# A change to a kernel

A Trainium2 kernel in raw Bass. Each change is traced through the code before it is run; then its result is given, and at the end why.

## The inputs

The reference program's inputs, by name, type and shape:

~~~text
L0_attn_hidden_states: float32 [1, 2048, 512]
L0_attn_q_w: float32 [512, 512]
L0_attn_q_b: float32 [512]
L0_attn_k_w: float32 [512, 512]
L0_attn_k_b: float32 [512]
L0_attn_v_w: float32 [512, 512]
L0_attn_v_b: float32 [512]
L0_attn_o_w: float32 [512, 512]
L0_attn_o_b: float32 [512]
L0_ffn_sw1: float32 [256, 512]
L0_ffn_swg: float32 [256, 512]
L0_ffn_sw2: float32 [512, 256]
L0_ffn_rw1: float32 [16, 256, 128]
L0_ffn_rwg: float32 [16, 256, 128]
L0_ffn_rw2: float32 [16, 128, 256]
L0_ffn_Wg: float32 [16, 512]
L0_ffn_Wdown: float32 [128, 512]
L0_ffn_Wup: float32 [512, 128]
L0_ffn_biases: float32 [16]
L1_attn_w_qkv: float32 [512, 1536]
L1_attn_w_out: float32 [512, 512]
L1_attn_q_gamma: float32 [32]
L1_attn_k_gamma: float32 [32]
L1_ffn_w_router: float32 [512]
L1_ffn_wq: float32 [512, 2048]
L1_ffn_bq: float32 [2048]
L1_ffn_wk: float32 [512, 1024]
L1_ffn_bk: float32 [1024]
L1_ffn_wv: float32 [512, 1024]
L1_ffn_bv: float32 [1024]
L1_ffn_wo: float32 [2048, 512]
L1_ffn_w_gate: float32 [512, 2048]
L1_ffn_w_up: float32 [512, 2048]
L1_ffn_w_down: float32 [2048, 512]
L1_ffn_ln1_w: float32 [512]
L1_ffn_ln2_w: float32 [512]
~~~

## The kernel

This version passes the check below. Parts that the changes do not touch are left out, as marked.

~~~python
from contextlib import ExitStack
import numpy as np
import concourse.bass as bass
from concourse import mybir
P = 128
F32 = mybir.dt.float32
F32R = mybir.dt.float32r
BF16 = mybir.dt.bfloat16
U32 = mybir.dt.uint32
I32 = mybir.dt.int32
ALU = mybir.AluOpType
ACT = mybir.ActivationFunctionType
# ... lines 13 to 15 left out
NT = T // P
NC = D // P
TB = 512
NB = T // TB
BT = TB // P
# ... lines 21 to 36 left out
        self.eng, self.sem, self.n = eng, sem, 0
# ... lines 38 to 57 left out
    def sb(self, name, shape, dt=F32):
        return self.stack.enter_context(self.nc.sbuf_tensor(self.tag + name, shape, dt))
# ... lines 60 to 63 left out
def stage_constants(nc, G, first_loads):
    zeroed, made, blocks = G.sem("const_zeroed"), G.sem("const_made"), G.sem("const_blocks")
    with nc.Block() as block:
# ... lines 67 to 70 left out
        def _(pool):
            pool.memset(G.ident[:, :], 0.0)
# ... lines 73 to 76 left out
            pool.affine_select(out=G.ident[:, :], in_=G.ident[:, :], compare_op=ALU.not_equal, fill=1.0,
# ... lines 78 to 85 left out
        def _(dve):
            dve.memset(G.headmask[:, :], 0.0).then_inc(blocks, 1)
            dve.memset(G.ones[:, :], 1.0)
            dve.memset(G.ksb[:, :, :], 0.0)
# ... lines 90 to 93 left out
            dve.tensor_copy(G.identb[:, :], G.ident[:, :])
            dve.tensor_copy(G.identr[:, :], G.ident[:, :]).then_inc(blocks, 1)
            dve.wait_ge(blocks, 2)
class SplitWeights:
    def __init__(self, G, M, tag, jobs, cols=1024, ring=2, stage=None, first=0, held=0):
        self.ring, self.first, self.held = ring, first, held
# ... lines 100 to 102 left out
        for hi, lo, src in jobs:
            chunks, n = src.shape[1], src.shape[2]
            step = max(1, min(chunks, cols // n))
            for c in range(0, chunks, step):
# ... lines 107 to 110 left out
    def at(self, n):
        return self.stage[:, (n + self.first) % self.ring, 0:self.pieces[n][0].shape[1]]
    def load(self, queue, first=0, end=None):
        for n in range(first, len(self.pieces) if end is None else end):
# ... lines 115 to 119 left out
    def high(self, act, first=0, end=None):
        for n in range(first, len(self.pieces) if end is None else end):
# ... lines 122 to 125 left out
    def low(self, dve, first=0, end=None):
        for n in range(first, len(self.pieces) if end is None else end):
# ... lines 128 to 136 left out
def stage_keys(nc, G, I, S, weights):
# ... lines 138 to 149 left out
    G.wt_out = G.sem("kv_wtout")
# ... lines 151 to 156 left out
    with ExitStack() as stack:
        M = Memory(nc, stack, "kv_")
# ... lines 159 to 169 left out
        def eT(b):
            return X[0:EXPERTS, b * BT, :]
        def wT(b):
            return X[0:EXPERTS, b * BT + 1, :]
# ... lines 174 to 200 left out
        def _(pe):
            def transposes(t):
# ... lines 203 to 205 left out
                for c in range(NC):
                    last = pe.transpose(pss[XT[t % 2]][:, c * P:(c + 1) * P],
                                        xn[:, t % RING, c * P:(c + 1) * P], G.ident[:, :])
# ... lines 209 to 224 left out
            def logits(b):
                if b >= 1:
                    pe.wait_ge(p1, b)
                pe.wait_ge(lo_ready, (b + 1) * BT)
# ... lines 229 to 243 left out
            for t in range(NT):
# ... lines 245 to 259 left out
                if t == GATES:
                    pe.wait_ge(p1, NB)
                    for n in range(NT):
                        cols = slice((n % BT) * P, (n % BT + 1) * P)
                        last = pe.transpose(pss[SMALL][:, n * EXPERTS:(n + 1) * EXPERTS], eT(n // BT)[:, cols],
                                            G.ident[0:EXPERTS, 0:EXPERTS])
                    last.then_inc(ez_mm, 1)
                if TURNED <= t:
                    b = t - TURNED
                    if b < NB:
                        pe.wait_ge(gate_done, 1)
                        wait(pe, wt_sb, b)
                        for k in range(BT):
                            last = pe.transpose(pss[SMALL][0:EXPERTS, k * P:(k + 1) * P], gw[:, b * BT + k, :], G.ident[:, :])
# ... lines 274 to 276 left out
        def _(act):
# ... lines 278 to 291 left out
            def features(t):
# ... lines 293 to 297 left out
                act.activation(ke[:, t % 2, :], ke[:, t % 2, :], ACT.Exp, scale=-1.0).then_inc(e_ready, 1)
# ... lines 299 to 311 left out
            for t in range(NT):
# ... lines 313 to 324 left out
                if t % 2 == 1 and t // 2 < NB:
                    b = t // 2
                    act.wait_ge(logit_ready, b + 1)
                    act.activation(eT(b), pss[SMALL][0:EXPERTS, :], ACT.Exp, scale=-1.0).then_inc(p1, 1)
# ... lines 329 to 430 left out
        G.sum_of = sum_of
def wait(eng, sem, value):
    if not isinstance(value, int) or value > 0:
# ... lines 434 to 439 left out
def stage_experts(nc, G, I, S):
# ... lines 441 to 449 left out
    with ExitStack() as stack:
        M = Memory(nc, stack, "ex_")
# ... lines 452 to 462 left out
        G.acc = acc
# ... lines 464 to 486 left out
        def _(pe):
# ... lines 488 to 496 left out
            def gates(i, k):
# ... lines 498 to 501 left out
                if isinstance(i, int) and i == 0 and k < U:
                    pe.wait_ge(xl_lo, b + 1)
                if isinstance(i, int) and i == 0 and k == 0:
# ... lines 505 to 512 left out
            def downs(i, k, first, last):
# ... lines 514 to 517 left out
                mm3(pe, acc[b][:, :], [(w(par, 2 * HID + half * P), (hh[:, s, :], hl[:, s, :]))],
                    start=first and 0 <= k < U and half == 0, stop=last and k >= U and half == 1,
# ... lines 520 to 522 left out
            def body(i, first, last):
                for k in range(2 * U):
# ... lines 525 to 527 left out
                    if not (first and k < LATE):
                        downs(i, k - LATE, first, last)
# ... lines 530 to 533 left out
        def _(act):
# ... lines 535 to 558 left out
            def body(i, first, last):
# ... lines 560 to 569 left out
        def _(pool):
# ... lines 571 to 581 left out
            def body(i, first, last):
# ... lines 583 to 588 left out
        def _(dve):
            for g in range(NC):
                dve.tensor_tensor(G.kvb[:, g, :], G.sum_of(g)[:, 0:P], G.headmask[:, :], ALU.mult)
            for g in range(NC):
                last = dve.tensor_tensor(G.ksb[:, g, :], G.headmask[:, 0:P:HD],
# ... lines 594 to 616 left out
            def body(i, first, last):
# ... lines 618 to 624 left out
def stage_attend0(nc, G, I):
# ... lines 626 to 629 left out
    G.u_mm = G.sem("o0_u_mm")
    acc_hi, acc_lo = G.sem("at_acc_hi"), G.sem("at_acc_lo")
    with ExitStack() as stack:
        M = Memory(nc, stack, "at_")
# ... lines 634 to 661 left out
        def _(pe):
            def turns():
                for g in range(NC):
                    last = pe.transpose(G.ps[TURN][:, g * P:(g + 1) * P], G.kvb[:, g, :], G.ident[:, :])
# ... lines 666 to 705 left out
            def spread(b, g):
# ... lines 707 to 709 left out
                elif g >= 2:
# ... lines 711 to 747 left out
        def _(act):
# ... lines 749 to 753 left out
            def features(b):
                for g in range(NC):
# ... lines 756 to 761 left out
                    act.activation(e[:, n % 2, :], e[:, n % 2, :], ACT.Exp, scale=-1.0).then_inc(e_done, 1)
# ... lines 763 to 774 left out
        def _(pool):
# ... lines 776 to 778 left out
            sums = G.ksb[:, :, :].rearrange("p (a b) j -> p a b j", b=2)
# ... lines 780 to 849 left out
def stage_output0(nc, G, I, S):
# ... lines 851 to 863 left out
    with ExitStack() as stack:
        M = Memory(nc, stack, "o0_")
# ... lines 866 to 973 left out
        def _(pe):
# ... lines 975 to 984 left out
            def output(t):
                b, k = t // BT, t % BT
# ... lines 987 to 1000 left out
            def transposes(t):
# ... lines 1002 to 1005 left out
                for c in range(NC):
                    last = pe.transpose(G.ps[6 + t % 2][:, c * P:(c + 1) * P], xn[:, t % RING, c * P:(c + 1) * P],
                                        G.ident[:, :])
# ... lines 1009 to 1017 left out
            for b in range(NB):
# ... lines 1019 to 1022 left out
                for k in range(BT):
                    t = b * BT + k
# ... lines 1025 to 1032 left out
        def _(act):
# ... lines 1034 to 1039 left out
            def highs(n):
                b, half = n // 2, n % 2
                act.wait_ge(h_done, n + 1)
                wait(act, o_mm, (b - 1) * BT)
# ... lines 1044 to 1082 left out
            for t in range(NT):
                b, k = t // BT, t % BT
# ... lines 1085 to 1102 left out
        def _(dve):
# ... lines 1104 to 1118 left out
            def total(t):
                dve.wait_ge(o_mm, t + 1)
                dve.wait_ge(xb_done, t + 1)
                dve.wait_ge(atl_done, (t // BT + 1) * NC)
# ... lines 1123 to 1150 left out
                dve.wait_ge(xn_ready, t + 1)
                wait(dve, sc_done, t)
                dve.scalar_tensor_tensor(weighed[:, :], xn[:, t % RING, :], 1.0, wr[:, :], ALU.mult, ALU.mult,
                                         accum_out=G.score[:, t:t + 1]).then_inc(sc_done, 1)
            gated(0)
            gated(1)
            attended(0, (0, 1))
            lows(0)
            attended(0, (2, 3))
            lows(1)
            gated(2)
            weights.low(dve, 0, QUERIES)
            lows(2)
            dve.memset(G.score[:, :], 0.0)
            for t in range(NT):
                b, k = t // BT, t % BT
                total(t)
                variance(t)
                if t >= 2:
                    low(t - 2)
                for n in halves_at(b, k):
                    gated(n)
                scales(t)
                if t >= 1:
                    score(t - 1)
                for n in halves_at(b, k):
                    lows(n)
                for n in pieces_at(b, k):
                    weights.low(dve, n, n + 1)
                attended(b + 1, groups_at(b, k))
            key_low(2)
            score(NT - 1)
            low(NT - 2)
            key_low(3)
            low(NT - 1)
            dve.wait_ge(kl_done, NC - POOLED)
            dve.wait_ge(sc_done, NT)
def stage_qkv(nc, G, I, S):
    names = ("q_mm", "k_mm", "v_mm", "sq", "ms", "sd", "rs", "sum", "t2", "y", "yt_mm", "hh", "hl", "v_sb", "link", "ones")
    q_mm, k_mm, v_mm, sq_done, ms_done, sd_done, rs_done, sum_done, t2_done, y_done, yt_mm, hh_done, hl_done, v_sb, link, ones_done = (
        G.sem("qkv_" + n) for n in names)
    first_in, score_mm, score_sb, score_out, vwh_done, vwl_done = (
        G.sem("qkv_" + n) for n in ("first_in", "score_mm", "score_sb", "score_out", "vwh", "vwl"))
    qk_out, v_out = ([G.lasting_sem(f"qkv_{n}{k}") for k in range(2)] for n in ("qk_out", "v_out"))
    G.qk_out, G.v_out = qk_out, v_out
    G.maxima_sems = [G.lasting_sem("l1_" + n) for n in ("a_mm", "a_red", "nm", "mh", "m", "mr_mm", "mr_sb")]
    a_mm, a_red, nm_done, mh_done, m_done, mr_mm, mr_sb = G.maxima_sems
# ... lines 1198 to 1204 stand in the diff
    MAXIMA = 5
    with ExitStack() as stack:
        M = Memory(nc, stack, "qkv_")
        assert nc.sbuf_base == G.acch_at
        M.sb("room", [P, 4, NC * D], F32R)
        w = {"k": (G.acch, G.accl), "v": (G.wql, G.wqh)}
        w["q"] = G.qw[:, 0, :], G.qw[:, 1, :]
        assert nc.sbuf_base == G.X_at
        M.sb("table_room", [P, 2, 2, NT, HD])
        tab = G.tab
        sq = M.sb("sq", [P, 2, D])
        ms, sd, rs = M.sb("ms", [P, 2, H0]), M.sb("sd", [P, 2, H0]), M.sb("rs", [P, 2, 2, H0])
        y, t1, t2 = (M.sb(n, [P, 2, D]) for n in ("y", "t1", "t2"))
        yh, yl = M.sb("yh", [P, 2, 2, NC, P], F32R), M.sb("yl", [P, 2, 2, NC, P], F32R)
        vs = M.sb("vs", [P, 2, H0, 2 * HD])
        mask = M.sb("mask", [P, BANK])
        scores = G.kvb[0:NT, 0, :]
        vbuf = [vs[:, t % 2, :, :] for t in range(NT - 1)] + [t1[:, :, :].rearrange("p k (h d) -> p (k h) d", d=2 * HD)]
        def value_bank(t):
            return 5 if t == 1 else 4
        def last_values(queue):
            queue.dma_start(S.v[:, :, NT - 1, :].rearrange("r p n -> p r n"),
                            vbuf[NT - 1].rearrange("p (r h) n -> p r (h n)", h=2)).then_inc(v_out[(NT - 1) % 2], 16)
        def store_heads(queue, t, k):
            for part, turned in enumerate((yh, yl)):
                queue.dma_start(S.qk[k, part, :, t * P:(t + 1) * P].rearrange("(g p) t -> p g t", p=P),
                                raw(turned[:, t % 2, k, :, :])).then_inc(qk_out[t % 2], 16)
        G.last_heads, G.last_values = store_heads, last_values
        G.clear_semaphores()
        block = stack.enter_context(nc.Block())
        @block.sync
        def _(sp):
            def first_pair(b):
                for k in range(2):
                    sp.wait_ge(qk_out[k], 64 * (2 * b + 2))
                cols = slice(b * TB, (b + 1) * TB)
                for dst, which in ((G.q0, 0), (G.k0, 1)):
                    for n, part in enumerate((0, which, 1 - which)):
                        sp.dma_start(raw(dst[n * HD:(n + 1) * HD, :, cols]),
                                     S.qk[which, part, 0:2 * HD, cols].rearrange("(h d) t -> d h t", h=2)
                                     ).then_inc(first_in, 16)
            def store_values(t):
                sp.wait_ge(v_sb, t + 1)
                sp.dma_start(S.v[:, :, t, :].rearrange("r p n -> p r n"),
                             vbuf[t].rearrange("p (r h) n -> p r (h n)", h=2)).then_inc(v_out[t % 2], 16)
            for t in range(NT):
                if t == NT - 1:
                    store_values(t - 1)
                if t < NT - 1:
                    sp.wait_ge(hl_done, 2 * (t + 1))
                    store_heads(sp, t, 0)
                    store_heads(sp, t, 1)
                if t == BT:
                    sp.wait_ge(score_sb, 1)
                    sp.dma_start(S.score.rearrange("(t p) -> t p", p=P), scores).then_inc(score_out, 16)
                if t in (0, 1):
# ... lines 1261 to 1267 stand in the diff
        @block.tensor
        def _(pe):
            def x(t, c):
                cols = slice(t * P, (t + 1) * P)
                return G.xTh[:, c, cols], G.xTl[:, c, cols]
            def product(t, n, bank):
                return mm3(pe, G.ps[bank], [(x(t, c), (w[n][0][:, c * D:(c + 1) * D], w[n][1][:, c * D:(c + 1) * D]))
                                            for c in range(NC)])
            def transposes(t):
                for k in range(2):
                    pe.wait_ge(y_done, 2 * t + k + 1)
                    wait(pe, hl_done, 2 * (t - 1) + k + 1)
                    if t == 0 and k == 1:
                        pe.wait_ge(score_sb, 1)
                    for g in range(NC):
                        last = pe.transpose(G.ps[6 + k][:, g * P:(g + 1) * P], y[:, k, g * P:(g + 1) * P], G.ident[:, :])
                    last.then_inc(yt_mm, 1)
            def queries(t):
                if t >= 2:
                    pe.wait_ge(sum_done, 2 * (t - 2) + 1)
                    product(t, "q", 2 * (t % 2)).then_inc(q_mm, 1)
            def keys(t):
                if t >= 2:
                    pe.wait_ge(sum_done, 2 * (t - 2) + 2)
                product(t, "k", 2 * (t % 2) + 1).then_inc(k_mm, 1)
            def maximum(n):
                u, kind, h = sequence[n][:3]
                bank = G.ps[MAXIMA]
                if kind == "chunk":
                    _, _, _, m, c, k0, k1 = sequence[n]
                    if n == 0:
                        pe.wait_ge(v_sb, 2)
                    if h == 0 and m == 0 and c == 0:
                        pe.wait_ge(first_in, 96 * (u + 1))
                    wait(pe, a_red, n)
                    qt = u * BT + m
                    pe.matmul(bank[:, 0:(k1 - k0) * P], G.q0[0:3 * HD, h, qt * P:(qt + 1) * P], G.k0[0:3 * HD, h, k0 * P:k1 * P],
                              start=True, stop=True).then_inc(a_mm, 1)
                else:
                    pe.wait_ge(a_red, n)
                    pe.wait_ge(m_done, 1)
                    for m in range(BT):
                        last = pe.matmul(bank[0:HD + 2, m * P:(m + 1) * P], G.mrow[:, m, 0:HD + 2], G.identr[:, :],
                                         start=True, stop=True)
                    last.then_inc(mr_mm, 1)
            def maxima(t, k):
# ... lines 1314 to 1325 left out
            pe.transpose(G.ps[7][0:NT, 0:P], G.score[:, :], G.ident[:, :]).then_inc(score_mm, 1)
# ... lines 1327 to 1346 left out
        def _(act):
# ... lines 1348 to 1354 left out
            def squares(t, k):
                if k == 1:
                    act.wait_ge(k_mm, t + 1)
                elif t >= 2:
# ... lines 1359 to 1366 left out
            def value(t):
# ... lines 1368 to 1370 left out
                elif t >= 2:
                    act.wait_ge(v_out[t % 2], 16 * (t // 2))
# ... lines 1373 to 1425 left out
        def _(dve):
# ... lines 1427 to 1460 left out
            def reduce(n):
                u, kind, h = sequence[n][:3]
                if kind == "rows":
                    return
                _, _, _, m, c, k0, k1 = sequence[n]
                width = (k1 - k0) * P
                dve.wait_ge(a_mm, n + 1)
                if k1 == u * BT + m + 1:
# ... lines 1469 to 1473 left out
                if n + 1 == plans[0].chunks:
                    negate()
            def negate():
                dve.wait_ge(a_red, plans[0].chunks)
# ... lines 1478 to 1485 left out
            def masks():
                dve.memset(mask[:, 0:BANK - P], 0.0)
                dve.memset(G.mx[:, :, :, :], NEG)
                dve.tensor_copy(mask[:, BANK - P:BANK], G.lower[:, :]).then_inc(mask_done, 1)
                dve.wait_ge(mask_done, 1)
                dve.tensor_copy(G.mrow[:, :, :].rearrange("p m n -> p (m n)"), mask[:, 0:BT * 2 * HD]).then_inc(mask_done, 1)
                dve.wait_ge(mask_done, 2)
            def maxima(t, k):
                for n in [n for at, n in made if at == t][k:k + 1]:
                    reduce(n)
            dve.wait_ge(G.tables, 4)
            turned(0, 0)
            for c in range(2):
                value_low(c)
            means(0)
            for c in range(2, NC):
                value_low(c)
            inverses(0)
            turned(0, 1)
            for t in range(1, NT):
                if t == BEGIN - 1:
                    masks()
                turned(t, 0)
                maxima(t, 0)
                means(t)
                turned(t, 1)
                inverses(t)
                maxima(t, 1)
                low(t - 1)
            low(NT - 1)
class Plan:
    def __init__(self, b):
        back = WINDOW // P
        q0, q1 = b * BT, (b + 1) * BT
        keys = [(kt, max(q0, kt), min(q1 - 1, kt + back)) for kt in range(max(0, q0 - back), q1)]
        self.keys = sorted(keys, key=lambda k: -(k[2] - k[1]))
        self.maxima = []
        for qt in range(q0, q1):
            first = max(0, qt - back)
            count = qt - first + 1
            pieces = max(-(-count // BT), 2 if count == BT else 1)
            cuts = [first + count * k // pieces for k in range(pieces + 1)]
            self.maxima.append((qt, list(zip(cuts, cuts[1:]))))
        self.chunks = 2 * sum(len(c) for _, c in self.maxima)
        self.back = back
def maxima_order(plans):
    sequence, late = [], []
# ... lines 1533 to 1539 stand in the diff
    n = (b1 - b0) * H0 * TB // P
    return dram[b0:b1].rearrange("b h t -> (b h t)").rearrange("(p n) -> p n", n=n)
def spread_inverses(queue, S, b, z, sem):
    for j in range(P // HD):
        queue.dma_start(z[j * HD:(j + 1) * HD, :, :],
                        S.rden[b].rearrange("(g j) t -> j g t", j=P // HD)[j].partition_broadcast(HD)).then_inc(sem, 16)
def stage_attend1(nc, G, I, S):
    K3 = 3 * HD
    KM = K3 + 2
    plans = [Plan(b) for b in range(NB)]
    PAIRS = H0 // 2
    keys_before = [sum(len(p.keys) for p in plans[:b]) for b in range(NB)]
    KEYS = sum(len(p.keys) for p in plans)
    chunks_before = [sum(p.chunks for p in plans[:b]) for b in range(NB)]
    CHUNKS = sum(p.chunks for p in plans)
    scale = 1.0 / float(np.sqrt(HD))
    s_mm, p_done, av_mm, o_sb, kones, link = (G.sem("l1_" + n) for n in ("s_mm", "p", "av_mm", "o_sb", "kones", "link"))
    a_mm, a_red, nm_done, mh_done, m_done, mr_mm, mr_sb = G.maxima_sems
    q_in, k_in, v_in = ([G.sem(f"l1_{n}{k}") for k in range(2)] for n in ("q_in", "k_in", "v_in"))
    o_out = [G.sem(f"l1_o_out{k}") for k in range(2)]
# ... lines 1560 to 1566 stand in the diff
    PR = 4
    LEAD = 37
    PLACES, PICKS = 4, 8
    MB = 3
    with ExitStack() as stack:
        M = Memory(nc, stack, "l1_")
        edges, cutoff, carry, mx, nm, mrow = M.sb("edges", [P, BANK + P]), G.stage, G.carry, G.mx, G.nm, G.mrow
        q, k = [G.q0, M.sb("q", [P, 2, T], F32R)], [G.k0, M.sb("k", [P, 2, T], F32R)]
        v0_at = nc.sbuf_base
        v = [M.sb(f"v{par}", [P, NT, 2, 2 * HD]) for par in range(2)]
        wraw = nc.alloc_sbuf_tensor_at("l1_wraw", [P, NC, D], F32, offset=v0_at)
        pt = nc.alloc_sbuf_tensor_at("l1_pt", [P, PR, 2, TB], F32, offset=G.qw_at)
        ob = M.sb("ob", [P, 2, TB])
        dn = M.sb("dn", [P, 2 * H0 * TB // P])
        sr, junk, same = G.out_o1[:, :, :].rearrange("p g n -> p (g n)"), M.sb("junk", [P, 2, T], BF16), M.sb("same", [P, 2, P])
        count, rank_of, sel = M.sb("count", [P, NT, 6]), M.sb("rank", [P, NT]), M.sb("sel", [P, NT], BF16)
        place, numi, ordi = M.sb("place", [P, NT]), M.sb("numi", [P, NT], I32), M.sb("ordi", [P, SEL], I32)
        order, before = M.sb("order", [P, SEL]), M.sb("before", [P, P])
        onehot, number = junk[:, :, :].rearrange("p a (b n) -> p (a b) n", n=SEL), M.sb("number", [P, NT, 2], BF16)
        onesb, parti = M.sb("onesb", [P, P], BF16), M.sb("parti", [P, NT], I32)
        picked = M.sb("picked", [P, NS, 2])
        turn = M.sb("turn", [P, 2])
        G.clear_semaphores()
        block = stack.enter_context(nc.Block())
        def unit(i, u):
            par, b = (u // NB) % 2, u % NB
            pair = i * 2 + u // NB
            return par, b, pair * KEYS + keys_before[b], pair * CHUNKS + chunks_before[b], pair * NB + b
        @block.sync
        def _(sp):
            def load(pair, par, early):
                if not early:
                    sp.wait_ge(av_mm, (pair - 1) * KEYS)
                rows = bass.ds(pair * 2 * HD, 2 * HD)
                for dst, which, sem in ((q, 0, q_in[par]), (k, 1, k_in[par])):
                    for n, part in enumerate((0, which, 1 - which)):
                        sp.dma_start(raw(dst[par][n * HD:(n + 1) * HD, :, :]),
                                     S.qk[which, part, rows, :].rearrange("(h d) t -> d h t", h=2)).then_inc(sem, 16)
                load_values(pair, par)
            def load_values(pair, par):
                sp.dma_start(v[par][:, :, :, :].rearrange("p t h n -> p (t h n)"),
                             S.v[bass.ds(pair, 1), :, :, :].rearrange("a p t n -> (a p) (t n)")).then_inc(v_in[par], 16)
            def store(queue, unit_no, pair, b):
                queue.wait_ge(o_sb, unit_no + 1)
                for h in range(2):
                    rows = slice(h * 2 * HD, h * 2 * HD + HD)
                    queue.dma_start(S.o[bass.ds(pair * 2 * HD + h * HD, HD), b * TB:(b + 1) * TB], ob[rows, b % 2, :]
                                 ).then_inc(o_out[b % 2], 16)
# ... lines 1615 to 1625 stand in the diff
                    sp.dma_start(raw(dst[0][n * HD:(n + 1) * HD, :, cols]),
                                 S.qk[which, part, 0:2 * HD, cols].rearrange("(h d) t -> d h t", h=2)
                                 ).then_inc(first_in, 16)
            load(1, 1, True)
            sp.dma_start(sr[:, :], S.score.partition_broadcast(P)).then_inc(sr_in, 16)
            load_routed_qkv(sp, G, I)
            def body(i, first, last):
                for u in range(2 * NB):
                    par, b, _, _, no = unit(i, u)
                    if last and u == NB + 1:
                        sp.wait_ge(o_out[0], 64 * (PAIRS * NB // 2 - 1))
                        sp.wait_ge(av_mm, (PAIRS - 1) * KEYS)
                        sp.dma_start(G.out_o[:, :, :], S.o[:, 0:TB].rearrange("(g p) t -> p g t", p=P)).then_inc(out_o_in, 16)
                    if last and u == NB + 2:
                        sp.wait_ge(o_out[1], 64 * (PAIRS * NB // 2 - 1))
                        sp.dma_start(dn[:, :], sums_of(S.den, 0, 2)).then_inc(den_in, 16)
                    if last and u == NB + 3:
                        sp.wait_ge(rden, 1)
                        sp.dma_start(sums_of(S.rden, 0, 2), dn[:, :]).then_inc(rden_out, 16)
                        sp.wait_ge(rden_out, 16)
                        spread_inverses(sp, S, 0, G.out_z, z_in)
                        sp.wait_ge(sel_done, 1)
                        sp.dma_start(G.out_o1[:, :, :], S.o[:, TB:2 * TB].rearrange("(g p) t -> p g t", p=P)).then_inc(out_o1_in, 16)
                    if last and u == 2 * NB - 1:
                        G.last_outputs = lambda queue, no=no, pair=i * 2 + par, b=b: store(queue, no, pair, b)
                    else:
                        store(sp, no, i * 2 + par, b)
                    if last and u == NB - 1:
                        sp.wait_ge(av_mm, (PAIRS - 1) * KEYS)
                        sp.dma_start(wraw[:, :, :], I["w_out"].rearrange("(c p) n -> p c n", p=P)).then_inc(w_in, 16)
                    if b == NB - 1 and not last:
                        load(i * 2 + 2 + par, par, False)
            looped(sp, PAIRS // 2, body)
            G.o_out = [(o_out[n], 64 * PAIRS * NB // 2) for n in range(2)]
            sp.wait_ge(out_o_in, 16)
            sp.wait_ge(out_o1_in, 16)
        assert KEYS % 2 == 0
        def position(u, j):
            return (u // NB) * KEYS + keys_before[u % NB] + j
        def cut(b, j):
            kt, qa, qz = plans[b].keys[j]
            return "diag" if kt == qa else "edge" if kt + plans[b].back == qz else None
        cuts_of = [sum(cut(b, j) is not None for j in range(len(plans[b].keys))) for b in range(NB)]
        def cuts_upto(i, u, j):
            par, b = u // NB, u % NB
            inside = sum(cut(b, n) is not None for n in range(j + 1))
            return (i * 2 + par) * sum(cuts_of) + sum(cuts_of[:b]) + inside
# ... lines 1673 to 1677 left out
        sequence = maxima_order(plans)
        SEQ = len(sequence)
        assert SEQ % MB == 0
        chunks_upto = [sum(e[1] == "chunk" for e in sequence[:n + 1]) for n in range(SEQ)]
        rows_upto = [n + 1 - c for n, c in enumerate(chunks_upto)]
        def released(i, n):
            if n < MB:
                if isinstance(i, int) and i == 0:
                    return None
                i, n = i - 1, n + SEQ
            if sequence[n - MB][1] == "chunk":
# ... lines 1689 to 1694 left out
        def due(i, pos, last):
            def upto(p):
                even = LEAD + round(SEQ * work[p + 1] / work[-1])
                return min(even, 17 + 8 * (p + 1)) if isinstance(i, int) and i == 0 else even
            for n in range(0 if pos < 0 else upto(pos - 2), upto(pos)):
                if n < SEQ:
                    if n >= G.MADE or not isinstance(i, int) or i > 0:
                        yield i, n
                elif not last:
                    yield i + 1, n - SEQ
        @block.tensor
        def _(pe):
            def maximum(i, n):
                u, kind, h = sequence[n][:3]
# ... lines 1709 to 1713 left out
                if kind == "chunk":
                    _, _, _, m, c, k0, k1 = sequence[n]
                    if h == 0 and m == 0 and c == 0:
                        if par == 0 and isinstance(i, int) and i == 0:
                            if b == NB - 1:
                                pe.wait_ge(first_in, 96)
                        elif b == 0:
                            pe.wait_ge(q_in[par], (i + par) * 48)
                            pe.wait_ge(k_in[par], (i + par) * 48)
                    qt = b * BT + m
                    out = bank[:, 0:(k1 - k0) * P]
                    pe.matmul(out, q[par][0:K3, h, qt * P:(qt + 1) * P], k[par][0:K3, h, k0 * P:k1 * P],
                              start=True, stop=True).then_inc(a_mm, 1)
                else:
                    pe.wait_ge(m_done, no + 1)
                    for m in range(BT):
                        last = pe.matmul(bank[0:HD + 2, m * P:(m + 1) * P], mrow[:, m, 0:HD + 2], G.identr[:, :],
                                         start=True, stop=True)
                    last.then_inc(mr_mm, 1)
            def scores(i, u, j):
                par, b, keys, _, no = unit(i, u)
                kt, qa, qz = plans[b].keys[j]
                n = keys + j
                wait(pe, p_done, n - 1)
                if j == 0:
                    pe.wait_ge(mr_sb, 2 * no + 2)
                    if isinstance(i, int) and i == 0 and u == NB:
                        pe.wait_ge(far_ones, 1)
                width = (qz - qa + 1) * P
                slot = step_slot(b, j)
                for h in range(2):
                    bank = G.ps[2 * slot + h]
                    last = pe.matmul(bank[:, 0:width], k[par][0:KM, h, kt * P:(kt + 1) * P],
                                     q[par][0:KM, h, qa * P:(qz + 1) * P], start=True, stop=True)
                last.then_inc(s_mm, 1)
            def places():
                pe.wait_ge(sel_done, 1)
                pe.wait_ge(a_red, PAIRS * CHUNKS)
                pe.wait_ge(mr_sb, PAIRS * NB * 2)
                pe.matmul(G.ps[6][:, 0:NT], G.strict[:, :], sel[:, :], start=True, stop=False, skip_group_check=True)
                for t in range(NT - 1):
                    last = pe.matmul(G.ps[6][:, t + 1:NT], onesb[:, :], sel[:, t:t + 1].to_broadcast([P, NT - 1 - t]),
                                     start=False, stop=t == NT - 2, skip_group_check=True)
                last.then_inc(pos_mm, 1)
            def picks():
                for m in range(NS):
                    for t in range(NT):
                        pe.wait_ge(oh_done, t + 1)
                        last = pe.matmul(G.ps[7][:, 2 * m:2 * m + 2], onehot[:, t, m * P:(m + 1) * P], number[:, t, :],
                                         start=t == 0, stop=t == NT - 1)
                last.then_inc(pick_mm, 1)
            def values(i, u, j):
                par, b, keys, _, no = unit(i, u)
                kt, qa, qz = plans[b].keys[j]
                n = keys + j
                if cut(b, j) is None:
                    pe.wait_ge(p_done, n + 1)
                else:
# ... lines 1772 to 1778 stand in the diff
                    last = pe.matmul(bank[h * 2 * HD:(h + 1) * 2 * HD, (qa - b * BT) * P:(qz + 1 - b * BT) * P],
                                     v[par][:, kt, h, :], pt[:, step_part(b, j), h, 0:(qz - qa + 1) * P],
                                     start=j == 0, stop=j == len(plans[b].keys) - 1)
                last.then_inc(av_mm, 1)
            for at in due(0, -1, False):
                maximum(*at)
            scores(0, 0, 0)
            scores(0, 0, 1)
            def body(i, first, last):
                for u in range(2 * NB):
                    b = u % NB
                    end = last and u == 2 * NB - 1
                    steps = len(plans[b].keys)
                    for j in range(0, steps, 2):
                        events = list(due(i, position(u, j + 1), last))
                        ahead = min(MB, len(events)) if j + 2 < steps else len(events)
                        for at in events[:ahead]:
                            maximum(*at)
                        if end and j == PLACES:
                            places()
                        if end and j == PICKS:
                            picks()
                        for n in range(2):
                            if j + 2 < steps:
                                scores(i, u, j + 2 + n)
                            elif not end:
                                scores(i, u + 1, n)
                        for at in events[ahead:]:
                            maximum(*at)
                        values(i, u, j)
                        values(i, u, j + 1)
            looped(pe, PAIRS // 2, body)
        @block.gpsimd
        def _(pool):
            for n in range(2):
                pool.wait_ge(G.v_out[n], 16 * NT // 2)
                pool.wait_ge(G.qk_out[n], 64 * NT // 2)
            pool.memset(before[:, :], 1.0).then_inc(iota_done, 1)
            pool.iota(numi[:, :], [[1, NT]], base=0, channel_multiplier=0).then_inc(iota_done, 1)
            pool.iota(parti[:, :], [[0, NT]], base=0, channel_multiplier=1).then_inc(iota_done, 1)
            pool.iota(ordi[:, :], [[1, SEL]], base=1, channel_multiplier=0).then_inc(iota_done, 1)
            pool.wait_ge(iota_done, 4)
            pool.affine_select(out=before[:, :], in_=before[:, :], compare_op=ALU.is_gt, fill=0.0, base=0,
                               pattern=[[-1, P]], channel_multiplier=1).then_inc(iota_done, 1)
            def masked(i, u, j):
                par, b, keys, _, no = unit(i, u)
                kt, qa, qz = plans[b].keys[j]
                at, sign = (0, 1) if cut(b, j) == "diag" else ((qz - qa) * P, -1)
                tile = pt[:, step_part(b, j), :, at:at + P]
                pool.wait_ge(p_done, keys + j + 1)
                wait(pool, cut_done, cuts_upto(i, u, j) - 1)
                pool.tensor_tensor(turn[:, :], before[:, 0:2], before[:, 0:2], ALU.mult)
                pool.affine_select(out=tile, in_=tile, compare_op=ALU.is_ge, fill=0.0, base=0,
                                   pattern=[[0, 2], [sign, P]], channel_multiplier=-sign).then_inc(cut_done, 1)
            pool.wait_ge(iota_done, 5)
            pool.wait_ge(a_red, 2 * MB)
            pool.memset(raw(k[1][K3:KM, :, :]), 1.0).then_inc(far_ones, 1)
            pool.wait_ge(far_ones, 1)
            def body(i, first, last):
                for u in range(2 * NB):
                    for j in range(len(plans[u % NB].keys)):
                        if cut(u % NB, j) is not None:
                            masked(i, u, j)
# ... lines 1842 to 1849 stand in the diff
                kt, qa, qz = plans[b].keys[j]
                n = keys + j
                width = (qz - qa + 1) * P
                slot = step_slot(b, j)
                act.wait_ge(s_mm, n + 1)
                wait(act, av_mm, n - PR + 1)
                act.activation(pt[:, step_part(b, j), :, 0:width],
                               G.banks[:, 2 * slot:2 * slot + 2, 0:width], ACT.Exp, scale=scale).then_inc(p_done, 1)
            def output(i, u):
                par, b, keys, _, no = unit(i, u)
                act.wait_ge(av_mm, keys + len(plans[b].keys))
                if i_at_least(i, u, 2):
                    act.wait_ge(o_out[b % 2], (i * 4 + (u // 2)) * 64)
                act.activation(ob[:, b % 2, :], G.ps[4], ACT.Copy).then_inc(o_sb, 1)
            def i_at_least(i, u, n):
                return not isinstance(i, int) or i * 2 * NB + u >= n
            def rows(i, n):
                u, kind, h = sequence[n][:3]
                if kind == "rows":
                    par, b, _, _, no = unit(i, u)
                    act.wait_ge(mr_mm, no + 1)
                    for h in range(2):
                        act.activation(q[par][K3:KM, h, b * TB:(b + 1) * TB], G.ps[5 + n % MB][h * HD:h * HD + 2, :],
                                       ACT.Copy).then_inc(mr_sb, 1)
            for at in due(0, -1, False):
                rows(*at)
            def body(i, first, last):
                for u in range(2 * NB):
                    for j in range(0, len(plans[u % NB].keys), 2):
                        exponentials(i, u, j)
                        exponentials(i, u, j + 1)
                        if j == 0 and u > 0:
                            output(i, u - 1)
                        if j == 0 and u == 0 and not first:
                            output(i - 1, 2 * NB - 1)
                        for at in due(i, position(u, j + 1), last):
                            rows(*at)
                        if last and u == 2 * NB - 1 and j == len(plans[u % NB].keys) - 2:
                            for g in range(NC):
                                act.wait_ge(on, g + 1)
                                act.activation(G.out_oh[:, g, :], G.out_o[:, g, :], ACT.Copy).then_inc(ohi, 1)
                        if last and u == NB + 1 and j < 4:
                            half = slice(j // 2 * 2 * D, (j // 2 + 1) * 2 * D)
                            act.wait_ge(w_in, 16)
                            act.wait_ge(av_mm, (PAIRS - 1) * KEYS)
                            act.activation(G.out_wh[:, half], wraw[:, j:j + 2, :].rearrange("p c n -> p (c n)"),
                                           ACT.Copy).then_inc(w_hi, 1)
# ... lines 1897 to 1900 left out
        def _(dve):
# ... lines 1902 to 1906 left out
            def reduce(i, n):
                if sequence[n][1] == "rows":
                    return
                u, _, h, m, c, k0, k1 = sequence[n]
                b, width = u % NB, (k1 - k0) * P
                qt = b * BT + m
# ... lines 1913 to 1922 left out
                if chunks_upto[n] == (u // NB) * CHUNKS + chunks_before[u % NB] + plans[u % NB].chunks:
                    negate(i, u)
            def negate(i, u):
                par, b, _, chunks, no = unit(i, u)
                pieces = max(len(c) for _, c in plans[b].maxima)
                dve.wait_ge(a_red, chunks + plans[b].chunks)
# ... lines 1929 to 1961 left out
            def ranked(position, tiles, first, steps):
                todo = [(t, n) for t in tiles for n in range(len(segments(t)) + 1)]
                upto = lambda p: min(len(todo), max(0, -(-len(todo) * (p - first + 1) // steps)))
# ... lines 1965 to 1979 left out
            def body(i, first, last):
                for u in range(2 * NB):
                    for j in range(len(plans[u % NB].keys)):
                        for at in due(i, position(u, j), last) if j % 2 else ():
                            reduce(*at)
                        if first:
# ... lines 1986 to 2008 left out
class Routed:
# ... lines 2010 to 2042 left out
    def transposed(self, pe, G, k):
        for m in range(NS):
            pe.wait_ge(self.hn_done, k * NS + m + 1)
            for c in range(NC):
                last = pe.transpose(G.ps[6 + m][:, c * P:(c + 1) * P], self.hn[:, m, c * P:(c + 1) * P], G.ident[:, :])
# ... lines 2048 to 2054 left out
def stage_output1(nc, G, I, S, R, out):
    ohi, olo, on, o_mm, res, link = (G.sem("o1_" + n) for n in ("hi", "lo", "on", "mm", "res", "link"))
# ... lines 2057 to 2062 left out
    with ExitStack() as stack:
        M = Memory(nc, stack, "o1_")
# ... lines 2065 to 2077 left out
        def _(sp):
# ... lines 2079 to 2104 left out
            for t in range(BT, 2 * BT):
# ... lines 2106 to 2108 left out
            for t in range(2 * BT, NT):
# ... lines 2110 to 2121 left out
        def _(act):
            G.last_outputs(act)
            def high(b, g):
                act.wait_ge(on, (b - 1) * NC + g + 1)
                if b >= 3:
                    act.wait_ge(o_mm, (b - 1) * BT)
                act.activation(oh[b][:, g, :], o[b][:, g, :], ACT.Copy).then_inc(ohi, 1)
            for t in range(NT):
                b, k = t // BT, t % BT
                if b + 1 < NB:
                    high(b + 1, k)
                elif k == 0:
# ... lines 2134 to 2137 left out
        def _(dve):
# ... lines 2139 to 2150 left out
            for t in range(NT):
                b, k = t // BT, t % BT
                if b + 1 < NB:
                    normal(b + 1, k)
                elif k == 0:
                    dve.wait_ge(gath, 16 * 4 * NS)
                    R.normalise(dve, chain, R.xs[:, :, :], 0)
                elif k == BT - 1:
# ... lines 2159 to 2165 left out
        def _(pe):
            for t in range(NT):
                b, k = t // BT, t % BT
# ... lines 2169 to 2189 left out
def stage_routed(nc, G, I, R, out):
    names = ("tab_mm", "tab", "qk_mm", "turn", "y", "hTh", "hTl", "vwh", "vwl", "v_mm", "v", "link")
# ... lines 2192 to 2211 left out
    with ExitStack() as stack:
        M = Memory(nc, stack, "ro_")
# ... lines 2214 to 2326 left out
        def _(pe):
# ... lines 2328 to 2345 left out
            for k in range(2):
                for m in range(NS):
                    last = pe.transpose(G.ps[6 + k][:, m * P:(m + 1) * P], cs[k][:, m, :], G.ident[:, :])
# ... lines 2349 to 2370 left out
            def spread(h):
                pe.wait_ge(pn_done, h + 1)
                wait(pe, pt_done, h - 1)
                for j in range(3):
                    last = pe.transpose(G.ps[2 + h % 2][:, j * P:(j + 1) * P], pr[:, h % 3, j * P:(j + 1) * P], G.ident[:, :])
# ... lines 2376 to 2407 left out
            for m in range(NS):
                pe.wait_ge(x1_done, m + 1)
                for c in range(NC):
                    last = pe.transpose(G.ps[6 + m][:, c * P:(c + 1) * P], x1[:, m, c * P:(c + 1) * P], G.ident[:, :])
# ... lines 2412 to 2425 left out
            def turned(j):
                pe.wait_ge(m_done, j + 1)
                wait(pe, ml_done, j - 1)
                for i in range(HB):
                    last = pe.transpose(G.ps[6 + j % 2][:, i * P:(i + 1) * P], mt[:, j % 2, i * P:(i + 1) * P], G.ident[:, :])
                last.then_inc(mt_mm, 1)
            def down(m, first, end):
                rows = slice(m * P, (m + 1) * P)
                for f in range(first, end):
# ... lines 2435 to 2451 left out
        def _(act):
# ... lines 2453 to 2475 left out
            def probabilities(h):
                for m in range(NS):
# ... lines 2478 to 2480 left out
                    act.activation(pr[:, h % 3, m * P:(2 * m + 1) * P], G.ps[SB[h % 3]][:, m * P:(2 * m + 1) * P], ACT.Exp,
# ... lines 2482 to 2504 left out
            def gate_up_high(fb, n):
                whole, hi, low, ln = gu_piece(fb, n)
                if n == 0:
# ... lines 2508 to 2510 left out
                    elif fb == 1:
# ... lines 2512 to 2543 left out
            for j in range(JOBS):
# ... lines 2545 to 2548 left out
                elif j < 6:
# ... lines 2550 to 2559 left out
        def _(dve):
# ... lines 2561 to 2654 left out
            for j in range(JOBS):
# ... lines 2656 to 2659 left out
                elif j < 6:
# ... lines 2661 to 2686 left out
class Globals:
    def __init__(self, nc, stack):
        self.nc, self.stack = nc, stack
        M = Memory(nc, stack)
        self.banks = stack.enter_context(nc.psum_tensor("banks", [P, 8, BANK], F32))
        self.ps = [self.banks[:, i, :] for i in range(8)]
        self.ident, self.identb = M.sb("ident", [P, P]), M.sb("identb", [P, P], BF16)
# ... lines 2694 to 2698 left out
        self.kvb, self.ksb = M.sb("kvb", [P, NC, P]), M.sb("ksb", [P, NC, P // HD])
        def inside(name, at, shape, dt=F32):
            return nc.alloc_sbuf_tensor_at(name, shape, dt, offset=kvb_at + at)
        self.mrow = inside("l1_mrow", P * 4, [P, BT, 2 * HD], F32R)
        self.mx, self.nm = inside("l1_mx", 3 * P * 4, [P, 2, BT, 3]), inside("l1_nm", 3 * P * 4 + 96, [P, 2, BT])
# ... lines 2704 to 2708 left out
    def sem(self, name):
        self.sems.append(self.nc.alloc_semaphore(name=name))
        return self.sems[-1]
# ... lines 2712 to 2719 left out
    S = Scratch(nc)
    with ExitStack() as stack:
        G = Globals(nc, stack)
# ... lines 2723 to 2851 left out
~~~

## The check

Each version is built for the chip and then run in the instruction-level simulator with its race detector on. The run must end, and the outputs must be finite and agree with the reference within bounds. A version can fail by a data race, a semaphore race, a deadlock, NaN or inf, wrong values, a read of memory that it has not written, or a refusal by the build. The simulator fills memory that was never written with NaN and refuses most reads of bytes that still belong to an earlier tile.

## Change 1, to the kernel above

~~~diff
--- before.py
+++ after.py
@@ -1198,7 +1198,7 @@
     mask_done = G.sem("qkv_mask")
     plans = [Plan(b) for b in range(NB)]
     sequence = maxima_order(plans)
-    BEGIN = 7
+    BEGIN = 8
     G.MADE = 2 * (NT - 1 - BEGIN) + 1
     assert sequence[G.MADE - 1] == (0, "rows", 0)
     made = [(t, n) for n in range(G.MADE) for t in [BEGIN + n // 2]]
@@ -1261,7 +1261,7 @@
                     store_values(t)
                 if 3 <= t < NT - 1:
                     store_values(t - 1)
-                if t % BT == 1 and t > BT:
+                if t % BT == 0 and t > 0:
                     first_pair(t // BT - 1)
             sp.wait_ge(first_in, 96 * (NB - 1))
             sp.wait_ge(score_out, 16)
@@ -1533,7 +1533,8 @@
     for u in range(2 * NB):
         chunks = [(u, "chunk", h, m, c, k0, k1) for h in range(2)
                   for m, (qt, cuts) in enumerate(plans[u % NB].maxima) for c, (k0, k1) in enumerate(cuts)]
-        sequence += chunks[:6] + late + chunks[6:]
+        behind = 4 if u == 1 else 6
+        sequence += chunks[:behind] + late + chunks[behind:]
         late = [(u, "rows", 0)]
     return sequence + late
 def sums_of(dram, b0, b1):
@@ -1560,7 +1561,7 @@
     den_in, rden, rden_out, z_in, out_o_in, out_o1_in = (
         G.sem("l1_" + n) for n in ("den_in", "rden", "rden_out", "z_in", "out_o_in", "out_o1_in"))
     w_in, w_hi, w_lo, on, ohi = (G.sem("l1_" + n) for n in ("w_in", "w_hi", "w_lo", "on", "ohi"))
-    first_in, far_ones = G.sem("l1_first_in"), G.sem("l1_far_ones")
+    first_in, far_ones, v_first = G.sem("l1_first_in"), G.sem("l1_far_ones"), G.sem("l1_v_first")
     cut_done = G.sem("l1_cut")
     sr_in, iota_done, se_link, sel_done, pos_mm, oh_done, pick_mm = (G.sem("se_" + n) for n in (
         "sr_in", "iota", "link", "sel", "pos_mm", "oh", "pick_mm"))
@@ -1615,11 +1616,19 @@
                     one = slice(h * 2 * HD + HD, h * 2 * HD + HD + 1)
                     queue.dma_start(S.den[b, bass.ds(pair * 2 + h, 1), :], ob[one, b % 2, :]
                                  ).then_inc(o_out[b % 2], 16)
+            for n in range(2):
+                sp.wait_ge(G.v_out[n], 16 * NT // 4)
+            sp.dma_start(v[0][:, 0:NT // 2, :, :], S.v[0, :, 0:NT // 2, :].rearrange("p t (h n) -> p t h n", h=2)
+                         ).then_inc(v_first, 16)
             G.last_values(sp)
             for n in range(2):
+                G.last_heads(sp, NT - 1, n)
+            for n in range(2):
+                sp.wait_ge(G.v_out[n], 16 * NT // 2)
+            sp.dma_start(v[0][:, NT // 2:NT, :, :], S.v[0, :, NT // 2:NT, :].rearrange("p t (h n) -> p t h n", h=2)
+                         ).then_inc(v_in[0], 16)
+            for n in range(2):
                 sp.wait_ge(G.qk_out[n], 64 * NT // 2)
-                sp.wait_ge(G.v_out[n], 16 * NT // 2)
-            load_values(0, 0)
             cols = slice((NB - 1) * TB, T)
             for dst, which in ((q, 0), (k, 1)):
                 for n, part in enumerate((0, which, 1 - which)):
@@ -1772,7 +1781,10 @@
                     pe.wait_ge(cut_done, cuts_upto(i, u, j))
                 if j == 0:
                     wait(pe, o_sb, no)
-                    if b == 0:
+                    first = par == 0 and isinstance(i, int) and i == 0
+                    if b == 0 and first:
+                        pe.wait_ge(v_first, 16)
+                    elif b == (2 if first else 0):
                         pe.wait_ge(v_in[par], (i + 1) * 16)
                 bank = G.ps[4]
                 for h in range(2):
@@ -1842,8 +1854,7 @@
             looped(pool, PAIRS // 2, body)
         @block.scalar
         def _(act):
-            for k in range(2):
-                G.last_heads(act, NT - 1, k)
+            act.activation(G.ksb[:, 0, 0:1], G.ident[:, 0:1], ACT.Exp)
             act.wait_ge(kones, 1)
             def exponentials(i, u, j):
                 par, b, keys, _, no = unit(i, u)
~~~

### Trace

1. The hunks, in order.
 - `BEGIN` goes from 7 to 8. It feeds `G.MADE`, `made` and the `masks()` trip.
 - `first_pair` moves to `t % BT == 0 and t > 0`. It touches qkv `first_in`, `qk_out`, `G.q0` and `G.k0`.
 - `maxima_order` puts `late` after 4 chunks when u is 1, instead of 6.
 - A new semaphore `v_first` is added.
 - SP now loads `v[0]` in two halves and issues `last_heads` itself.
 - PE `values` waits on `v_first` at b=0 and on `v_in[0]` at b=2, in the first pair only.
 - ACT drops `last_heads` and runs an Exp into `G.ksb[:, 0, 0:1]`.

2. Does the assert on `sequence[G.MADE - 1]` hold?
 - The shapes fit NT=16, NB=BT=NC=4, D=512, HD=32.
 - Plan 0 has counts 1, 2, 3, 4, so 1+1+1+2 pieces. Two heads give 10 chunks.
 - Before, the row entry was at 10+6=16 and MADE was 2*8+1=17. Now it is at 10+4=14 and MADE is 2*7+1=15.
 - `made` puts n=0,1 at t=8, n=10,11 at t=13 and n=14 alone at t=15, k=0. The assert holds and every entry has a trip.

3. Can the qkv wait `first_in >= 96*(u+1)` be filled by a later pair?
 - `first_pair(1)` is issued at SP t=8, after `hl_done >= 18`. Low(8) produces that count in DVE trip 9.
 - DVE ran `maxima(8, 0)`, hence `reduce(0)` with `a_mm >= 1`, in trip 8. PE had then passed its wait for 96.
 - For u=1, n=10 falls at t=13, k=0. `first_pair(2)` at SP t=12 needs low(12), which closes DVE trip 13 after both `maxima(13, ...)`.
 - PE has therefore passed 192 first. No mixed fill exists, with one trip less slack than before.

4. Does `first_pair(0)` at t=4 wait soundly on `qk_out`?
 - It needs 128 on each parity. Parity 1 has only tiles 1 and 3 issued, an exact 128.
 - Parity 0 also has tile 4 in flight. Tile 4 was rewritten into `yh[:, 0]`, the buffer tile 2's store reads. The reuse wait is in left-out lines; the former placement had tiles 4 and 5 in flight and needed the same guard on both parities.
 - No cycle appears: the wait needs only stores already issued.

5. What changes at the start of attend1 because MADE is 15?
 - `due(0, -1, False)` runs to `min(37, 17) = 17`. It used to yield nothing; now it yields n=15 and 16.
 - PE and ACT both have a prelude loop over it. The next call at pos 1 starts at `upto(-1)` = 17, so nothing repeats.
 - DVE must reduce 15 and 16 as well. Its prelude, if any, lies in the left-out lines before `body`. Without one, DVE's `negate` for u=1 would wait for ever on `a_red`, two increments short. This stays an open risk.

6. Are banks and operands free for n=15 and 16?
 - They use banks 5 and 6. `released(0, 15)` looks at sequence[12], a chunk already reduced.
 - Bank 5 last held the rows of n=14, which ACT copied in qkv. Formerly `scores(0, 0, 0)` waited on `mr_sb` before bank 5 was reused; now n=15 comes first.
 - The order then rests on the stage boundary with `G.clear_semaphores()`. The same boundary also orders scores into banks 0 to 3 against qkv readers.
 - q and k columns for u=1 were covered by qkv's `first_in` waits. n=17 waits on the rows of n=14, already made.

7. Can the new wait `v_out[n] >= 16*NT//4 = 64` be met by wrong tiles?
 - Tiles 0 to 7 give 4 stores per parity, so 64.
 - `value(t)` has `act.wait_ge(v_out[t % 2], 16 * (t // 2))`: tile 14 needed 112 and tile 13 needed 96. SP issued those stores after `v_sb`, so tiles through 12 had landed.
 - The Trainium skill's DMA page warns that two DMAs sharing a semaphore can fill a count early. Here the earlier full counts close it. The second wait is for 128, the total.

8. Does the early write to `v[0]` hit bytes a deferred DMA still reads?
 - From the common base `acch_at`, qkv has room 0 to 32 KiB, table_room to 40, sq to 44, small tiles to 44.5, y to 48.5, t1 to 52.5, t2 to 56.5, yh to 64.5, yl to 72.5.
 - attend1 has edges to 2.5, q to 18.5, k to 34.5, v0 to 42.5, v1 to 50.5, ob to 54.5.
 - The first half of v0 is 34.5 to 38.5, inside table_room. The second half touches only the table and sq. Neither meets t1, yh or yl.
 - v1, at t1, is loaded by `load(1, 1, True)`, still after both full waits.

9. Does `ob` now race with the `last_values` read of t1?
 - `ob[:, 0]` spans 50.5 to 52.5 KiB and t1 ends at 52.5. Formerly PE's `v_in` wait ordered this; `v_first` comes before `last_values` is issued.
 - ACT `output(0, 0)` waits on `av_mm`. At b=0 keys 0 to 3 all have kt == qa, so each is "diag" and `values` waits on `cut_done`.
 - Pool increments `cut_done` only after its opening waits for `v_out` at 128 and `qk_out` at 512. The chain closes the race.

10. Which value tiles are read before `v_in[0]`?
 - u=0 reads kt 0 to 3 and u=1 reads at most kt 7, all in the first half. b=2 is the first to reach kt 8, and it waits for 16.
 - For i>=1 `first` is false and b=0 waits `(i+1)*16`, matching one increment per load. `v_first` has one producer.
 - Both views are p, t, h, n with h=2 and n=64.

11. Are the SP `last_heads` and the ACT Exp sound?
 - The same DMAs raise `qk_out[1]` by 64, before SP waits for 512. SP's waits ahead of them need only `last_values` and earlier stores, so there is no cycle.
 - Exp reads fp32 `G.ident` and writes one column of `G.ksb`, a legal ScalarE operand pair. `kvb` is followed by `ksb`, and mrow, mx and nm end at byte 1664 of kvb's 2048. The printed readers of `ksb` are earlier stages.

12. The riskiest printed access is `ob` over t1, closed by Pool's `v_out` wait through `cut_done`. What remains is the unseen DVE prelude and the stage boundary for bank 5. The printed lines show no fault, so a pass is the forecast.

Verdict before the run: it passes the check (chance of passing: 75 in 100).

### Result

The version passed the check. It also gave the right result on a Trainium2 chip.

## Why change 1 passed

A near version failed with a data race:

~~~text
RaceCondition: Single-core race (core 0)
WRITE(l1_warm) without proper synchronization with prior op READ(qkv_vs) that updates qkv_v_out0 to 128, but this WRITE only waited on qkv_v_out0 >= 112. The prior op is SDMA packets on HWDGE queue of SP (qSPDynamicHW) engines 0,1,2,3,4,5,6,7,8,9,10,11,12,13,14,15 (#221 on engine 0).
Prior Instruction I-5587 :  SP DMACopy wait:S[qkv_v_sb]>=15 out=[dt.float32@layer1_v_set+1792:[[2048, 128], [262144, 8], [1, 128]]] in=[dt.float32@qkv_vs_set:[[2048, 128], [128, 8], [1, 128]]] queue=qSPDynamicHW mode=Copy oob_is_err=True cce_op=AluOpType.bypass single_packet=False ant_dge_precooked=True  update:S[qkv_v_out0]+=16
[cut]
~~~

From that version to this one:

~~~diff
--- before.py
+++ after.py
@@ -1587,5 +1587,5 @@
         onesb, parti = M.sb("onesb", [P, P], BF16), M.sb("parti", [P, NT], I32)
         picked = M.sb("picked", [P, NS, 2])
-        turn, warm = M.sb("turn", [P, 2]), M.sb("warm", [P, 1])
+        turn = M.sb("turn", [P, 2])
         G.clear_semaphores()
         block = stack.enter_context(nc.Block())
@@ -1855,5 +1855,5 @@
         @block.scalar
         def _(act):
-            act.activation(warm[:, :], G.ident[:, 0:1], ACT.Exp)
+            act.activation(G.ksb[:, 0, 0:1], G.ident[:, 0:1], ACT.Exp)
             act.wait_ge(kones, 1)
             def exponentials(i, u, j):
~~~

The easiest place to break was the new first instruction on ACT, `act.activation(G.ksb[:, 0, 0:1], G.ident[:, 0:1], ACT.Exp)`, which no wait in `stage_attend1` precedes. At that point value stores from the previous stage can still be reading SBUF.

The near version wrote `warm`, an `M.sb` tile of this stage, and its message says that those bytes overlap `qkv_vs`. The earlier read, I-5587, is the store of tile 14: its offset 1792 is 14*128, and it is the eighth even store, which brings `qkv_v_out0` to 128. ACT had waited only for 112, likely through `act.wait_ge(v_out[t % 2], 16 * (t // 2))` at t=14, which covers the stores through tile 12. Nothing ordered the write after that DMA read.

The passing line writes `G.ksb`, which `Globals` allocates beside `kvb`, outside the tiles that the stages lay over each other. The overlays at `kvb_at` whose sizes are printed end at byte 1664 of kvb's 2048. The printed reads of `ksb` are in earlier stages.

The rule comes from the message: for an engine's write over a reused buffer, a wait for less than the count that the pending DMA read itself reaches is not enough by itself. What the near version does on a chip was not run.

The trace in hindsight. The forecast was right. Step 11 decided it, by placing `G.ksb` beside `kvb` with only earlier readers.

Step 3's "one trip less slack than before" is false: reduce(0) to low went from trips 7 and 10 to trips 8 and 9, two less.

Step 8's "From the common base `acch_at`" is contradicted: on the printed sizes that puts `warm` near 67.5 KiB, inside yl, while the message puts it in `qkv_vs`, from 72.5. This stage's base is likely at least 5 KiB higher. So "`ob` now race with the `last_values` read of t1" (step 9, repeated in step 12) names the wrong buffer: ob then lies past t1, over yh. Pool's `qk_out` wait still closes that. Step 8's "inside table_room" and "touches only the table and sq" fall with the base: 5 KiB or more higher, the first half of v0 ends past table_room and the second starts past it; if the second reaches t1, its waits for 128 cover that read.

Steps 4, 5 and 6 rested on left-out lines; the pass settles them.

To carry over. When an instruction is added at the head of a stage that reuses SBUF, place its destination in bytes against the previous stage's tiles, and check that its engine is ordered behind every DMA still reading the bytes it writes, for example by its own wait for the full count or by a chain like step 9's.
